# A change to a kernel

A Trainium2 kernel in raw Bass. Each change is traced through the code before it is run; then its result is given, and at the end why.

## The inputs

From the reference program:

~~~python
kernel_name = 'mk_vit_tower_d1_tok_img1024_r4_ebd50e'
~~~

The reference program's inputs, by name, type and shape:

~~~text
x: float32 [64, 3, 256, 256]
L0_tok_scharr: float32 [2, 1, 3, 3]
L0_attn_w: float32 [256]
L0_attn_u: float32 [256]
L0_attn_time_mix_k: float32 [1, 1, 256]
L0_attn_time_mix_v: float32 [1, 1, 256]
L0_attn_time_mix_r: float32 [1, 1, 256]
L0_attn_Wk: float32 [256, 256]
L0_attn_Wv: float32 [256, 256]
L0_attn_Wr: float32 [256, 256]
L0_attn_Wo: float32 [256, 256]
L0_ffn_Wg: float32 [8, 256]
L0_ffn_ln_scale: float32 [8, 256]
L0_ffn_ln_bias: float32 [8, 256]
L0_ffn_W1: float32 [8, 256, 64]
L0_ffn_b1: float32 [8, 64]
L0_ffn_W2: float32 [8, 64, 256]
L0_ffn_b2: float32 [8, 256]
~~~

## The kernel

This version passes the check below. Parts that the changes do not touch are left out, as marked.

~~~python
import concourse.bass as bass
from concourse import mybir
from contextlib import ExitStack
F32 = mybir.dt.float32
F32R = mybir.dt.float32r
BF16 = mybir.dt.bfloat16
ALU = mybir.AluOpType
ACT = mybir.ActivationFunctionType
AXIS_X = mybir.AxisListType.X
GRAY_WEIGHTS = (0.2989, 0.587, 0.114)
LN_EPS = 1e-5
# ... lines 12 to 23 stand in the diff
    def filling(self):
        return isinstance(self.j, int) and UNROLL * self.j + self.u < FFN
    def first(self):
        return isinstance(self.j, int) and UNROLL * self.j + self.u == 0
    def has(self, stage):
        return not isinstance(self.j, int) or 0 <= UNROLL * self.j + self.u - stage < self.pairs
    def buf(self, stage, n=2):
        return (self.u - stage) % n
    def count(self, stage, per_pair, k, back=0):
        v = self.j * (UNROLL * per_pair) + (per_pair * (self.u - stage - back) + k)
        return min(max(0, v), per_pair * self.pairs) if isinstance(v, int) else v
    def dma_count(self, stage, dmas, n=2, back=0):
        v = self.j * (UNROLL // n * 16 * dmas) + 16 * dmas * ((self.u - stage - back) // n + 1)
        return max(0, v) if isinstance(v, int) else v
    def results(self, k, back=0):
        return RESULTS_AHEAD + self.count(FFN, 2, k, back)
def vision_layer(nc, x, scharr, w, u, time_mix_k, time_mix_v, time_mix_r, Wk, Wv, Wr, Wo,
                 Wg, ln_scale, ln_bias, W1, b1, W2, b2, out):
    B, NCOL, T, D = x.shape
    E, _, H = W1.shape
    P = 128
    PAIRS = B // 2
    HALF = T // P
    CH = D // P
    NB = HALF * 2
    NM = E * H // P
    assert T == 256 and D == 256 and NCOL == 3 and E == 8 and E * H == 512
    assert PAIRS % UNROLL == 0 and PAIRS // UNROLL >= 2
# ... lines 52 to 69 stand in the diff
        step_diff = normed
        mixed_hi, mixed_lo = [[sb(f"mixed_{n}_{part}", [P, NB, T], F32R) for n in "kvr"] for part in ("hi", "lo")]
        gap = sb("gap", [P, NB, T])
        v_sb = sb("v_sb", [P, NB, T])
# ... lines 74 to 86 left out
        normed2 = sb("normed2", [P, NB, D])
        normed2_hi = sb("normed2_hi", [P, CH, 2, T], F32R)
        normed2_lo = sb("normed2_lo", [P, CH, 2, T], F32R)
# ... lines 90 to 98 left out
        best = sb("best", [P, NB])
        rank = sb("rank", [P, NB, E])
# ... lines 101 to 109 stand in the diff
        w1_hi, w1_lo = [sb(f"w1_{n}", [P, CH, E * H], F32R) for n in ("hi", "lo")]
        b1_full = sb("b1_full", [P, NM])
        w2_sb = sb("w2_sb", [P, NM, D])
        b2_parts = sb("b2_parts", [P, D], BF16)
        mask_rows = sb("mask_rows", [P, E * H], BF16)
        exp_w = sb("exp_w", [P, CH])
        neg_exp_w = sb("neg_exp_w", [P, CH])
        cap_less_u = sb("cap_less_u", [P, CH])
# ... lines 118 to 127 stand in the diff
        b2_raw = edge[3][:, 2, :]
# ... lines 129 to 141 stand in the diff
        BANK_EDGE, BANK_WO, BANK_K, BANK_V, BANK_R = (0, 1, 2, 3), (4, 5), (6, 7), (0, 1), (7, 0)
        BANK_W = (5, 6, 7, 4)
# ... lines 144 to 159 stand in the diff
        s_normed, s_normed_ps, s_normed_t = sem("normed"), sem("normed_ps"), sem("normed_t")
        s_diff, s_mixed, s_proj_ps = sem("diff"), sem("mixed"), sem("proj_ps")
        s_mixed_hi, s_mixed_lo = sem("mixed_hi_done"), sem("mixed_lo_done")
        s_rwkv_hi, s_rwkv_lo = sem("rwkv_hi_done"), sem("rwkv_lo_done")
        s_v, s_gate = sem("v"), sem("gate")
        s_max, s_gap, s_fresh_arg, s_decay_arg, s_cap_arg, s_exps = [sem(n) for n in (
            "max_done", "gap_done", "fresh_arg", "decay_arg", "cap_arg", "exps")]
        s_den_state, s_den, s_fresh_v, s_num_state = [sem(n) for n in (
            "den_state_done", "den_done", "fresh_v_done", "num_state_done")]
        s_log_den, s_recip, s_bonus_v, s_num, s_gated, s_rwkv = [sem(n) for n in (
# ... lines 170 to 173 left out
        s_shift = sem("shift")
        s_normed_i = (s_normed, s_normed2)
        s_logits_sum = sem("logits_sum")
        s_logits, s_best, s_hits, s_ranked, s_best_rank, s_route, s_route_ps, s_route_t = [sem(n) for n in (
            "logits", "best_done", "hits", "ranked", "best_rank_done", "route", "route_ps", "route_t")]
        s_hidden_ps, s_hidden, s_y_ps, s_result = [sem(n) for n in (
            "hidden_ps", "hidden_done", "y_ps", "result_done")]
        def run_steps(eng, step, setup_before={}):
            for i in range(UNROLL):
# ... lines 183 to 194 stand in the diff
        def _(sp):
            def load_planes(j, c, buf):
                for half in range(HALF):
                    first = j * (UNROLL * 6) + 6 * c
# ... lines 199 to 211 stand in the diff
                     for r, t in zip(ROW_TM, (time_mix_k, time_mix_v, time_mix_r))]
            rows += [(ROW_SCALE, ln_scale.rearrange("e (r c) -> (e r) c", c=P)),
                     (ROW_BIAS, ln_bias.rearrange("e (r c) -> (e r) c", c=P)),
                     (ROW_B1, b1.rearrange("e h -> (e h)").rearrange("(r c) -> r c", c=P))]
# ... lines 216 to 222 stand in the diff
                for ct in range(CH):
                    sp.dma_start(w1_raw[:, ct, :].rearrange("p (e h) -> p e h", e=E),
                                 W1[:, ct * P:(ct + 1) * P, :].rearrange("e p h -> p e h")).then_inc(s_w1_in, 16)
                for i in range(3):
                    sp.dma_start(b2_raw[32 * i:32 * i + E, :], b2).then_inc(s_b2_in, 16)
                sp.dma_start(w_raw[3], Wo.rearrange("(a p) c -> p a c", p=P)).then_inc(s_wo_in, 16)
# ... lines 229 to 256 stand in the diff
                        sp.wait_ge(s_result, at.results(half + 1))
# ... lines 258 to 288 stand in the diff
                pool.memset(t[:, :, 0:1], 0.0)
            for e in range(E):
                pool.memset(descending[:, e:e + 1], float(E - e))
# ... lines 292 to 298 stand in the diff
        def _(dve):
            own = [0]
            def done(ins):
# ... lines 302 to 351 stand in the diff
            def setup_projections():
# ... lines 353 to 359 stand in the diff
                    split_weights(i, 1.0)
                assert own[0] == SETUP_PROJECTIONS
            def setup_first():
# ... lines 363 to 369 left out
            def setup_output_projection():
# ... lines 371 to 375 left out
                for m in range(NM):
                    for i in range(2):
                        rows = slice(64 * i, 64 * i + 64)
                        col = m * E + 2 * m + i
                        ins = dve.tensor_tensor(b1_full[rows, m:m + 1], b1_ps[rows, col:col + 1],
# ... lines 381 to 410 left out
            def residual(half, at):
                dve.wait_ge(s_wo_ps, at.count(PROJ, 2, half + 1))
# ... lines 413 to 432 stand in the diff
                                      AXIS_X, ALU.add).then_inc(s_logits_sum, 1)
                if at.has(EDGE):
                    edge_sum(0, at)
                if at.has(WKV):
                    dve.wait_ge(s_gated, at.count(WKV, 1, 1, back=1))
# ... lines 438 to 440 left out
                if at.has(WKV):
                    dve.wait_ge(s_gap, at.count(WKV, 2, 2, back=1))
# ... lines 443 to 457 left out
                if at.has(FFN):
# ... lines 459 to 475 left out
                    dve.tensor_tensor(groups[:, :, 3, 0:E], rank[:, :, :],
                                      best_rank[:, :].unsqueeze(2).to_broadcast([P, NB, E]),
                                      ALU.not_equal).then_inc(s_route, 1)
                if at.has(PROJ):
                    dve.wait_ge(s_result, at.results(2, back=1))
                    residual(0, at)
                    residual(1, at)
                if at.has(PROJ):
                    dve.wait_ge(s_resid, at.count(PROJ, 2, 2))
                    layer_norm_moments(1, resid[at.buf(PROJ)])
# ... lines 486 to 504 stand in the diff
                    dve.scalar_tensor_tensor(out=neg_shift[:, :], in0=moments[0][:, :, 0], scalar=-1.0,
                                             in1=rstd[0][:, :], op0=ALU.mult, op1=ALU.mult).then_inc(s_shift, 1)
                if at.has(PROJ):
                    dve.wait_ge(s_rstd[1], at.count(PROJ, 1, 1))
                    dve.wait_ge(s_normed2_ps, at.count(PROJ, 2, 2, back=1))
                    for b in range(NB):
# ... lines 511 to 518 stand in the diff
                                           ALU.mult, ALU.add).then_inc(s_den_state, 1)
                    dve.wait_ge(s_v, at.count(WKV, 2, 2))
                    dve.wait_ge(s_den_state, at.count(WKV, 1, 1))
                    dve.tensor_tensor(fresh[:, :, 1:T + 1], fresh[:, :, 1:T + 1], v_sb[:, :, :],
                                      ALU.mult).then_inc(s_fresh_v, 1)
                    dve.wait_ge(s_exps, at.count(WKV, 3, 3))
                    dve.tensor_tensor(den[:, :, :], bonus[:, :, :], den_state[:, :, 0:T],
# ... lines 526 to 533 stand in the diff
                                           ALU.mult, ALU.add).then_inc(s_num_state, 1)
                    dve.wait_ge(s_num_state, at.count(WKV, 1, 1))
# ... lines 536 to 538 left out
                if at.has(PROJ):
                    dve.wait_ge(s_hidden_ps, at.count(FFN, 4, 4))
                    for ct in range(CH):
                        dve.wait_ge(s_normed2_hi, at.count(PROJ, 2, ct + 1))
# ... lines 543 to 545 left out
                if at.has(WKV):
                    dve.wait_ge(s_num, at.count(WKV, 1, 1))
# ... lines 548 to 555 stand in the diff
                        dve.wait_ge(s_y_ps, at.count(FFN, 2, half + 1))
                        dve.tensor_tensor(edge[at.buf(FFN, 4)][:, 2 * half:2 * half + 2, :],
                                          pair_view(bank[BANK_Y[half]]), resid[at.buf(FFN)][:, 2 * half:2 * half + 2, :],
                                          ALU.add).then_inc(s_result, 1)
                if at.has(WKV):
                    dve.wait_ge(s_gated, at.count(WKV, 1, 1))
                    dve.wait_ge(s_recip, at.count(WKV, 1, 1))
                    dve.tensor_tensor(rwkv, bonus[:, :, :], den[:, :, :], ALU.mult).then_inc(s_rwkv, 1)
# ... lines 564 to 580 left out
            def mix(i, at):
                for ct in range(CH):
                    seg = slice(2 * ct, 2 * ct + 2)
                    ins = dve.scalar_tensor_tensor(
# ... lines 585 to 588 left out
            def mixed_rest(i, stage, at):
                dve.wait_ge(s_mixed_hi, at.count(stage, 3, i + 1))
                dve.wait_ge(s_proj_ps, at.count(stage, 6, 2 * i + 2, back=1))
                dve.tensor_tensor(mixed_lo[i][:, :, :], mixed[i], mixed_hi[i][:, :, :].bitcast(F32), ALU.subtract
                                  ).then_inc(s_mixed_lo, 1)
            def flat(t):
# ... lines 595 to 605 stand in the diff
                act.wait_ge(s_moments[i], at.count(stage, 1, 1))
                act.activation(log_var[i][:, :], moments[i][:, :, 1], ACT.Ln, bias=eps[:, i:i + 1],
                               scale=1.0 if i == 0 else 1.0 + LN_EPS).then_inc(s_log_var[i], 1)
                act.wait_ge(s_log_var[i], at.count(stage, 1, 1))
                act.activation(rstd[i][:, :], log_var[i][:, :], ACT.Exp, scale=-0.5).then_inc(s_rstd[i], 1)
# ... lines 611 to 617 stand in the diff
                    act.activation(dst, bank[BANK_EDGE[2 * half + c]][:, :], ACT.Abs).then_inc(s_abs, 1)
# ... lines 619 to 631 stand in the diff
                if at.u == 0:
                    act.preload_act_table_set("natural_log_exp_and_others")
                if at.has(WKV):
                    act.wait_ge(s_mixed_lo, at.count(WKV, 3, 2))
                    copy_v(0, at)
                    act.wait_ge(s_num_state, at.count(WKV, 1, 1, back=1))
# ... lines 638 to 671 left out
                if at.has(EDGE) and (at.has(PROJ) or not at.filling()):
                    reciprocal_std(0, EDGE, at)
                if at.has(PROJ):
# ... lines 675 to 682 stand in the diff
                        act.activation(hidden[:, m, :, :], pair_view(bank[BANK_HIDDEN[m]]), ACT.Gelu,
# ... lines 684 to 687 left out
                if at.has(PROJ):
                    act.wait_ge(s_hidden_ps, at.count(FFN, 4, 4))
                    for ct in range(CH):
                        act.wait_ge(s_normed2_ps, at.count(PROJ, 2, ct + 1))
                        act.activation(normed2_hi[:, ct, :, :], pair_view(bank[BANK_NORMED2[ct]]), ACT.Copy
                                       ).then_inc(s_normed2_hi, 1)
                if at.has(WKV):
# ... lines 695 to 702 stand in the diff
                    act.activation(den[:, :, :], den[:, :, :], ACT.Ln).then_inc(s_log_den, 1)
                    act.wait_ge(s_log_den, at.count(WKV, 1, 1))
                    act.activation(den[:, :, :], den[:, :, :], ACT.Exp, scale=-1.0).then_inc(s_recip, 1)
                if at.has(EDGE):
                    act.wait_ge(s_mixed, at.count(EDGE, 3, 3, back=1))
                    for ct in range(CH):
                        act.wait_ge(s_normed_ps, at.count(EDGE, 2, ct + 1))
                        act.activation(normed_t[:, 2 * ct:2 * ct + 2, 1:T + 1], pair_view(bank[BANK_NORMED[ct]]),
                                       ACT.Copy).then_inc(s_normed_t, 1)
                if at.has(WKV):
                    act.wait_ge(s_wo_ps, at.count(PROJ, 2, 2))
                    act.wait_ge(s_rwkv, at.count(WKV, 1, 1))
                    act.activation(rwkv_hi[:, :, :], rwkv, ACT.Copy).then_inc(s_rwkv_hi, 1)
# ... lines 716 to 718 left out
            def normalise(at):
                act.wait_ge(s_normed_ps, at.count(EDGE, 2, 2, back=1))
                act.wait_ge(s_mixed, at.count(EDGE, 3, 3, back=1))
                act.wait_ge(s_shift, at.count(EDGE, 1, 1))
                for b in range(NB):
# ... lines 724 to 733 stand in the diff
                act.activation(mixed_hi[i][:, :, :], mixed[i], ACT.Copy).then_inc(s_mixed_hi, 1)
# ... lines 735 to 738 left out
            def copy_v(ct, at):
                act.wait_ge(s_proj_ps, at.count(WKV, 6, 3 + ct))
                act.activation(v_sb[:, 2 * ct:2 * ct + 2, :], pair_view(bank[BANK_V[ct]]), ACT.Copy
                               ).then_inc(s_v, 1)
# ... lines 743 to 749 stand in the diff
                for ct in range(CH):
                    for dt in range(CH):
# ... lines 752 to 758 stand in the diff
            for i in range(3):
                ins = transposed_weights(i)
            ins.then_inc(s_pe_setup, 1)
            pe.wait_ge(s_dve_setup, SETUP_CONV)
            def before_projections():
                pe.wait_ge(s_dve_setup, SETUP_PROJECTIONS)
# ... lines 765 to 776 left out
            def before_experts():
                pe.wait_ge(s_w2_in, 16)
                pe.wait_ge(s_cleared, CLEARED_MASK)
            def project(at, i, ct, dst):
                for kt in range(CH):
                    for n, (weights, part) in enumerate(((w_hi, mixed_hi), (w_lo, mixed_hi), (w_hi, mixed_lo))):
                        ins = pe.matmul(dst[:, :], weights[i][:, kt, ct * P:(ct + 1) * P],
                                        part[i][:, 2 * kt:2 * kt + 2, :].rearrange("p i t -> p (i t)"),
                                        start=(kt == 0 and n == 0), stop=(kt == CH - 1 and n == 2))
# ... lines 786 to 793 stand in the diff
                            pe.wait_ge(s_gate, at.count(WKV, 2, 2, back=1))
                        elif n < 3:
# ... lines 796 to 810 stand in the diff
                    project(at, 0, 0, bank[BANK_K[0]])
                    pe.wait_ge(s_gate, at.count(WKV, 2, 1, back=1))
                    if at.has(FFN):
                        pe.wait_ge(s_logits_sum, at.count(FFN, 1, 1))
                    project(at, 0, 1, bank[BANK_K[1]])
                    pe.wait_ge(s_mixed_lo, at.count(WKV, 3, 2))
                    for ct in range(CH):
                        pe.wait_ge(s_abs, at.count(EDGE, 4, ct + 1))
# ... lines 819 to 825 left out
                if at.has(FFN):
                    pe.wait_ge(s_normed2_lo, at.count(FFN, 2, 2))
                    for m in range(NM):
                        ps = bank[BANK_HIDDEN[m]]
# ... lines 830 to 832 left out
                        elif m < 3:
                            pe.wait_ge(s_resid, at.count(PROJ, 2, m))
                        else:
                            pe.wait_ge(s_gap, at.count(WKV, 2, 1))
                        for kt in range(CH):
                            for n, (weights, part) in enumerate(((w1_hi, normed2_hi), (w1_lo, normed2_hi),
                                                                 (w1_hi, normed2_lo))):
                                pe.matmul(ps[:, :], weights[:, kt, m * P:(m + 1) * P],
                                          part[:, kt, :, :].rearrange("p i t -> p (i t)"),
# ... lines 842 to 848 stand in the diff
                                    ins = pe.transpose(route_ps[:, col:col + P], route[:, 2 * half + i, :], ident_bf[:, :])
                            ins.then_inc(s_route_ps, 1)
                        if m == 1:
                            pe.wait_ge(s_route_t, at.count(FFN, 1, 1))
# ... lines 853 to 872 left out
                if at.has(FFN):
                    pe.wait_ge(s_hidden, at.count(FFN, 4, 4))
                    for half in range(HALF):
                        for i in range(2):
                            ps = bank[BANK_Y[half]][:, i * D:(i + 1) * D]
                            rows = slice(half * P, (half + 1) * P)
# ... lines 879 to 889 left out
                if at.has(PROJ):
                    pe.wait_ge(s_normed2_lo, at.count(PROJ, 2, 2))
                    pe.wait_ge(s_gate, at.count(WKV, 2, 1))
                    for half in range(HALF):
                        for i in range(2):
                            rows = slice(half * P, (half + 1) * P)
# ... lines 896 to 901 left out
            def transposed(src, n, ct):
                for i in range(2):
                    for half in range(HALF):
                        col = i * T + half * P
# ... lines 906 to 908 left out
            def output_projection(half, at):
                for i in range(2):
                    for kt in range(CH):
                        for n, (part, weights) in enumerate(((rwkv_hi, w_hi), (rwkv_hi, w_lo), (rwkv_lo, w_hi))):
                            ins = pe.matmul(bank[BANK_WO[half]][:, i * D:(i + 1) * D],
# ... lines 914 to 921 stand in the diff
_OUTS = [((64, 256, 256), 'float32')]
# ... lines 923 to 940 left out
~~~

## The check

Each version is built for the chip and then run in the instruction-level simulator with its race detector on. The run must end, and the outputs must be finite and agree with the reference within bounds. A version can fail by a data race, a semaphore race, a deadlock, NaN or inf, wrong values, a read of memory that it has not written, or a refusal by the build. The simulator fills memory that was never written with NaN and refuses most reads of bytes that still belong to an earlier tile. The race detector takes semaphore waits and drains, with what follows from them, as order. Queue order serves between TensorE's matmuls and transposes, except in the row-tile case below; on another engine it does not order a compute instruction's write after an earlier compute instruction's read, whatever the distance. It also counts as data races, when nothing orders them, two engines on one PSUM bank and 32-partition quadrant, reads included; two matmuls from different row tiles of one tiling mode into one bank and quadrant; and two Pool instructions in which different Q7 cores both read or both write the same 16 partitions, the cores being counted from each operand's start partition. A wait on an engine's compute instruction covers its earlier compute instructions. Most reads of SBUF or PSUM bytes last written under another tensor's name are refused, padding included.

## Change 1, to the kernel above

~~~diff
--- before.py
+++ after.py
@@ -12,12 +12,12 @@
 NEVER = -1e38
 BONUS_CAP = 40.0
 MASK_OUT = -float(2 ** 40)
-GRAY, EDGE, WKV, PROJ, FFN = range(5)
+LOAD, GRAY, EDGE, WKV, PROJ, FFN = range(6)
 RESULTS_AHEAD = 2
 UNROLL = 4
-SETUP_HALO_GRAY, SETUP_HALO, SETUP_IDENT, SETUP_PARAMS = 3, 4, 6, 14
-SETUP_CONV, SETUP_PROJECTIONS, SETUP_EXPERTS, SETUP_ALL = 14, 21, 32, 36
-CLEARED_B2, CLEARED_SHIFT, CLEARED_BUILT_SHIFT, CLEARED_MASK = 1, 2, 5, 8
+SETUP_PARAMS, SETUP_CONV = 7, 7
+SETUP_PROJECTIONS, SETUP_EXPERTS, SETUP_ALL = 14, 25, 29
+CLEARED_B2, CLEARED_IDENT, CLEARED_TAPS, CLEARED_MASK = 1, 3, 7, 10
 class Step:
     def __init__(self, j, u, pairs):
         self.j, self.u, self.pairs = j, u, pairs
@@ -52,18 +52,23 @@
     ROW_W, ROW_U, ROW_TM = 0, 2, (4, 6, 8)
     ROW_SCALE, ROW_BIAS, ROW_B1 = 10, 10 + E * CH, 10 + 2 * E * CH
     ROWS = ROW_B1 + NM
+    ROW_TILE = 32
+    TILES = T // ROW_TILE
+    PITCH = D + 2
+    IMAGE = (T + 2) * PITCH
+    TAPS = 3 * ROW_TILE + 6
+    X_DMAS = 10
     x_planes = x.rearrange("n c h w -> (n c) h w")
-    gray_halo_dram = nc.dram_tensor("gray_halo_dram", [2, P, D + 2], F32).ap()
+    gray_dram = nc.dram_tensor("gray_dram", [2, 2, T + 2, PITCH], F32).ap()
     with ExitStack() as ctx:
         def sb(name, shape, dt=F32):
             return ctx.enter_context(nc.sbuf_tensor(name, shape, dt))
         def sem(name):
             return ctx.enter_context(nc.semaphore(name))
         planes = [sb(f"planes{i}", [P, NB, NCOL, D]) for i in range(2)]
-        gray = sb("gray", [P, NB, D])
-        gray_hi = sb("gray_hi", [P, NB, D + 2], F32R)
-        gray_lo = sb("gray_lo", [P, NB, D + 2], F32R)
-        halo = sb("halo", [P, 2, 2, D], F32R)
+        gray = sb("gray", [P, NB, PITCH])
+        rows_in = sb("rows_in", [P, TILES, 2, D])
+        zero_row = sb("zero_row", [4, PITCH])
         edge = [sb(f"edge{i}", [P, NB, D]) for i in range(4)]
         normed = sb("normed", [P, NB, D])
         normed_t = sb("normed_t", [P, NB, T + 1])
@@ -101,9 +106,8 @@
         best_rank = sb("best_rank", [P, NB])
         ident = sb("ident", [P, P])
         ident_bf = sb("ident_bf", [P, P], BF16)
-        band_hi = sb("band_hi", [P, 6, P], F32R)
-        band_lo = sb("band_lo", [P, 6, P], F32R)
-        band_halo = sb("band_halo", [P, 2 * HALF, P], F32R)
+        taps = sb("taps", [P, 3, ROW_TILE])
+        conv_w = sb("conv_w", [P, 2, ROW_TILE])
         params = sb("params", [P, ROWS])
         w_hi, w_lo = [[sb(f"w_{n}_{p}", [P, CH, D], F32R) for n in "kvro"] for p in ("hi", "lo")]
         wg_parts = sb("wg_parts", [P, CH, 2 * E], F32R)
@@ -118,10 +122,7 @@
         cap = sb("cap", [P, 1])
         eps = sb("eps", [P, 2])
         descending = sb("descending", [P, E])
-        scharr_all = sb("scharr_all", [P, 18])
         scharr_dj = sb("scharr_dj", [P, 6])
-        scharr_hi = sb("scharr_hi", [P, 6], F32R)
-        scharr_lo = sb("scharr_lo", [P, 6], F32R)
         w_raw = [(gate, bonus)[i // 2][:, 2 * (i % 2):2 * (i % 2) + 2, :] for i in range(4)]
         wg_raw = edge[3][0:E, 0, :]
         params_raw = edge[3][0:ROWS, 1, 0:P]
@@ -129,13 +130,7 @@
         b2_rest = edge[3][:, 3, :]
         b2_mid = den_state[:, 0, 0:128].bitcast(BF16)
         w1_raw = hidden[:, 0:2, :, :].rearrange("p a b c -> p a (b c)")
-        halo_planes = v_sb[:, 0:3, :]
-        halo_gray = v_sb[:, 3, :]
-        halo_hi, halo_lo = [t[:, 0, :, :].rearrange("p i t -> p (i t)")[:, 0:D + 2]
-                            for t in (normed2_hi, normed2_lo)]
         w1_scaled = resid[0][:, :, :].rearrange("p (a b) d -> p a (b d)", a=CH)
-        shift = normed2[:, 0:3, 0:P]
-        band = normed[:, 0:3, :].rearrange("p a (b m) -> p (a b) m", b=2)
         bank = [ctx.enter_context(nc.psum_tensor(f"bank{i}", [P, 512], F32)) for i in range(8)]
         logits_parts = bank[7][:, 0:NB * 2 * E].rearrange("p (b e) -> p b e", b=NB)
         route_ps = bank[2][:, 0:256].bitcast(BF16)
@@ -144,16 +139,16 @@
         BANK_HIDDEN, BANK_NORMED2, BANK_Y, BANK_NORMED = (3, 4, 5, 6), (1, 2), (3, 4), (5, 6)
         params_ps, wg_ps, b1_ps = bank[0][:, 0:ROWS], bank[5][:, 0:CH * E], bank[5][:, 64:64 + NM * E]
         planes_in = [sem(f"planes_in{i}") for i in range(2)]
-        s_params_in, s_scharr_in, s_scharr_dj_in = sem("params_in"), sem("scharr_in"), sem("scharr_dj_in")
+        s_params_in, s_scharr_dj_in, s_borders = sem("params_in"), sem("scharr_dj_in"), sem("borders")
         s_wo_in = sem("wo_in")
         s_w_in, s_wg_in, s_w1_in, s_w2_in = sem("w_in"), sem("wg_in"), sem("w1_in"), sem("w2_in")
-        s_b2_in, s_halo_planes_in = sem("b2_in"), sem("halo_planes_in")
+        s_b2_in = sem("b2_in")
         s_cleared, s_built = sem("cleared"), sem("built")
         s_dve_setup, s_act_setup, s_pe_setup = sem("dve_setup"), sem("act_setup"), sem("pe_setup")
-        halo_in = sem("halo_in")
+        gray_out = [sem(f"gray_out{i}") for i in range(2)]
+        s_rows_loaded = sem("rows_loaded")
         stored = [sem(f"stored{i}") for i in range(4)]
-        s_red, s_red_green, s_gray, s_gray_hi, s_gray_lo = [sem(n) for n in (
-            "red", "red_green", "gray_done", "gray_hi_done", "gray_lo_done")]
+        s_red_blue, s_gray = sem("red_blue"), sem("gray_done")
         s_edge_ps, s_abs, s_edge = sem("edge_ps"), sem("abs"), sem("edge_done")
         s_stats, s_moments, s_log_var, s_rstd = [[sem(f"{n}{i}") for i in range(2)] for n in (
             "stats", "moments", "log_var", "rstd")]
@@ -183,12 +178,14 @@
                 if i in setup_before:
                     setup_before[i]()
                 step(Step(0, i, PAIRS))
-            if UNROLL in setup_before:
-                setup_before[UNROLL]()
-            with eng.Fori(1, PAIRS // UNROLL) as j:
+            for i in range(UNROLL):
+                if UNROLL + i in setup_before:
+                    setup_before[UNROLL + i]()
+                step(Step(1, i, PAIRS))
+            with eng.Fori(2, PAIRS // UNROLL) as j:
                 for i in range(UNROLL):
                     step(Step(j, i, PAIRS))
-            for i in range(UNROLL):
+            for i in range(FFN):
                 step(Step(PAIRS // UNROLL, i, PAIRS))
         block = ctx.enter_context(nc.Block())
         @block.sync
@@ -199,13 +196,14 @@
                     src = x_planes[bass.ds(first, 6), half * P:(half + 1) * P, :]
                     sp.dma_start(planes[buf][:, 2 * half:2 * half + 2, :, :].rearrange("p i c w -> p (i c) w"),
                                  src.rearrange("n p w -> p n w")).then_inc(planes_in[buf], 16)
-            for i in range(3):
-                sp.dma_start(halo_planes[:, i, :], x[:, i, P - 1:P + 1, :].rearrange("n r w -> n r w")
-                             ).then_inc(s_halo_planes_in, 16)
-            sp.dma_start(scharr_all[:, :], scharr.rearrange("o i h w -> (o i h w)")
-                         .partition_broadcast(P)).then_inc(s_scharr_in, 16)
-            for i in range(3):
-                sp.dma_start(scharr_dj[32 * i:32 * i + 3, :], scharr.rearrange("o i h w -> w (o i h)"),
+            load_planes(0, 0, 0)
+            for dj in range(3):
+                sp.dma_start(scharr_dj[ROW_TILE * dj:ROW_TILE * (dj + 1), :],
+                             bass.AP(scharr.tensor, dj, [[0, ROW_TILE], [3, 6], [1, 1]]),
+                             allow_slow_non_contiguous=True).then_inc(s_scharr_dj_in, 16)
+            for k in range(2):
+                sp.dma_start(scharr_dj[3 * ROW_TILE + 3 * k:3 * ROW_TILE + 3 * k + 3, :],
+                             bass.AP(scharr.tensor, 0, [[1, 3], [3, 6], [1, 1]]),
                              allow_slow_non_contiguous=True).then_inc(s_scharr_dj_in, 16)
             rows = [(ROW_W, w.rearrange("(r c) -> r c", c=P)), (ROW_U, u.rearrange("(r c) -> r c", c=P))]
             rows += [(r, t.rearrange("a b (r c) -> (a b r) c", c=P))
@@ -216,7 +214,6 @@
             sp.wait_ge(s_cleared, CLEARED_B2)
             for r, src in rows:
                 sp.dma_start(params_raw[r:r + src.shape[0], :], src).then_inc(s_params_in, 16)
-            load_planes(0, 0, 0)
             for src, dst in zip((Wk, Wv, Wr), w_raw):
                 sp.dma_start(dst, src.rearrange("(a p) c -> p a c", p=P)).then_inc(s_w_in, 16)
             def load_later_weights():
@@ -229,28 +226,35 @@
                 sp.dma_start(wg_raw, Wg).then_inc(s_wg_in, 16)
                 sp.dma_start(w2_sb[:, :, :], W2.rearrange("e h d -> (e h) d").rearrange("(m p) d -> p m d", p=P)
                              ).then_inc(s_w2_in, 16)
-            sp.wait_ge(s_cleared, CLEARED_SHIFT)
-            sp.wait_ge(s_dve_setup, SETUP_HALO)
-            for i in range(4):
-                part, rows = i // 2, slice(64 * (i % 2), 64 * (i % 2) + 64)
-                sp.dma_start(gray_halo_dram[part, rows, :], (halo_hi, halo_lo)[part][rows, :].bitcast(F32)
-                             ).then_inc(stored[i], 16)
-            for i in range(4):
-                sp.wait_ge(stored[i], 16)
             sp.wait_ge(s_built, 1)
+            for k in range(2):
+                sp.dma_start(bass.AP(gray_dram.tensor, k * (T + 1) * PITCH, [[IMAGE, 4], [1, PITCH]]),
+                             zero_row[:, :]).then_inc(s_borders, 16)
+            sp.wait_ge(s_borders, 32)
             def step(at):
+                if at.has(LOAD) and not at.first():
+                    sp.wait_ge(s_gray, at.count(LOAD, 1, 1, back=2))
+                    load_planes(at.j, at.u, at.buf(LOAD))
                 if at.has(GRAY):
                     b = at.buf(GRAY)
-                    sp.wait_ge(s_gray, at.count(GRAY, 1, 1, back=2))
-                    if not at.first():
-                        load_planes(at.j, at.u, b)
+                    sp.wait_ge(s_gray, at.count(GRAY, 1, 1))
+                    for half in range(HALF):
+                        dst = gray_dram[b, :, 1 + half * P:1 + (half + 1) * P, :].rearrange("i p w -> p i w")
+                        sp.dma_start(dst, gray[:, 2 * half:2 * half + 2, :]).then_inc(gray_out[b], 16)
                     sp.wait_ge(s_edge_ps, at.count(GRAY, 4, 4, back=1))
-                    for i, part in enumerate((0, 0, 1)):
-                        row = at.j * (UNROLL * 4) + 4 * at.u
-                        src = bass.AP(gray_halo_dram.tensor, part * P * (D + 2) + row * (D + 2),
-                                      [[1, 3], [D + 2, 4], [1, D]])
-                        dst = halo[32 * i:32 * i + 3, :, :, :].bitcast(F32).rearrange("p i r w -> p (i r) w")
-                        sp.dma_start(dst, src).then_inc(halo_in, 16)
+                    sp.wait_ge(gray_out[b], at.dma_count(GRAY, HALF))
+                    for i in range(2):
+                        base = (2 * b + i) * IMAGE
+                        for dj in range(3):
+                            src = bass.AP(gray_dram.tensor, base + PITCH + dj,
+                                          [[PITCH, ROW_TILE], [ROW_TILE * PITCH, TILES], [1, D]])
+                            sp.dma_start(rows_in[ROW_TILE * dj:ROW_TILE * (dj + 1), :, i, :], src
+                                         ).then_inc(s_rows_loaded, 16)
+                        for k in range(2):
+                            src = bass.AP(gray_dram.tensor, base + k * (ROW_TILE + 1) * PITCH,
+                                          [[1, 3], [ROW_TILE * PITCH, TILES], [1, D]])
+                            first = 3 * ROW_TILE + 3 * k
+                            sp.dma_start(rows_in[first:first + 3, :, i, :], src).then_inc(s_rows_loaded, 16)
                 if at.has(FFN):
                     b = at.buf(FFN, 4)
                     for half in range(HALF):
@@ -258,31 +262,37 @@
                         first = at.j * (UNROLL * 2) + 2 * (at.u - FFN)
                         dst = out[bass.ds(first, 2), half * P:(half + 1) * P, :].rearrange("n p w -> p n w")
                         sp.dma_start(dst, edge[b][:, 2 * half:2 * half + 2, :]).then_inc(stored[b], 16)
-            run_steps(sp, step, {1: load_later_weights})
+            run_steps(sp, step, {2: load_later_weights})
             for i in range(4):
-                sp.wait_ge(stored[i], 16 + 16 * HALF * PAIRS // 4)
+                sp.wait_ge(stored[i], 16 * HALF * PAIRS // 4)
         @block.gpsimd
         def _(pool):
             pool.memset(b2_raw, 0.0).then_inc(s_cleared, 1)
-            for t in (halo_hi, halo_lo):
-                pool.memset(t[:, 0:1].bitcast(F32), 0.0)
-                pool.memset(t[:, D + 1:D + 2].bitcast(F32), 0.0)
-            pool.memset(shift, 0.0).then_inc(s_cleared, 1)
-            pool.wait_ge(s_cleared, CLEARED_SHIFT)
+            pool.memset(ident[:, :], 0.0).then_inc(s_cleared, 1)
+            pool.wait_ge(s_cleared, 2)
+            pool.affine_select(out=ident[:, :], in_=ident[:, :], compare_op=ALU.not_equal, fill=1.0,
+                               base=0, pattern=[[-1, P]], channel_multiplier=1).then_inc(s_cleared, 1)
+            pool.memset(taps[:, :, :], 0.0).then_inc(s_cleared, 1)
+            pool.wait_ge(s_cleared, 4)
             for di in range(3):
-                pool.affine_select(out=shift[:, di, :], in_=shift[:, di, :], compare_op=ALU.not_equal, fill=1.0,
-                                   base=1 - di, pattern=[[-1, P]], channel_multiplier=1).then_inc(s_cleared, 1)
+                for dj in range(3):
+                    rows = slice(ROW_TILE * dj, ROW_TILE * (dj + 1))
+                    pool.affine_select(out=taps[rows, di, :], in_=taps[rows, di, :], compare_op=ALU.not_equal,
+                                       fill=1.0, base=1 - di, pattern=[[-1, ROW_TILE]], channel_multiplier=1)
+            pool.memset(taps[3 * ROW_TILE:TAPS, 2, ROW_TILE - 1:ROW_TILE], 1.0).then_inc(s_cleared, 1)
+            pool.wait_ge(s_cleared, 5)
+            pool.memset(taps[3 * ROW_TILE:3 * ROW_TILE + 3, 2, ROW_TILE - 1:ROW_TILE], 0.0).then_inc(s_cleared, 1)
+            pool.memset(taps[3 * ROW_TILE:3 * ROW_TILE + 3, 0, 0:1], 1.0).then_inc(s_cleared, 1)
             pool.memset(mask_rows[:, :], MASK_OUT).then_inc(s_cleared, 1)
-            pool.wait_ge(s_cleared, 6)
+            pool.wait_ge(s_cleared, 8)
             pool.affine_select(out=mask_rows[:, :], in_=mask_rows[:, :], compare_op=ALU.is_ge, fill=0.0,
                                base=96 * H, pattern=[[1, E * H]], channel_multiplier=-H).then_inc(s_cleared, 1)
-            pool.wait_ge(s_cleared, 7)
+            pool.wait_ge(s_cleared, 9)
             pool.affine_select(out=mask_rows[:, :], in_=mask_rows[:, :], compare_op=ALU.is_ge, fill=0.0,
                                base=H - 1 - 96 * H, pattern=[[-1, E * H]], channel_multiplier=H).then_inc(s_cleared, 1)
-            pool.memset(halo[:, :, :, :].bitcast(F32), 0.0)
-            for g in (gray_hi, gray_lo):
-                pool.memset(g[:, :, 0:1].bitcast(F32), 0.0)
-                pool.memset(g[:, :, D + 1:D + 2].bitcast(F32), 0.0)
+            pool.memset(zero_row[:, :], 0.0)
+            pool.memset(gray[:, :, 0:1], 0.0)
+            pool.memset(gray[:, :, D + 1:D + 2], 0.0)
             pool.memset(normed_t[:, :, 0:1], 0.0)
             pool.memset(max_state[:, :, 0:1], NEVER)
             for t in (fresh, decay):
@@ -292,7 +302,6 @@
             pool.memset(cap[:, :], BONUS_CAP)
             pool.memset(eps[:, 0:1], LN_EPS)
             pool.memset(eps[:, 1:2], LN_EPS * LN_EPS)
-            pool.memset(band_halo[:, :, :].bitcast(F32), 0.0)
             pool.memset(b2_parts[:, :], 0.0)
             pool.memset(route[:, :, :], 0.0).then_inc(s_built, 1)
         @block.vector
@@ -302,50 +311,22 @@
                 own[0] += 1
                 ins.then_inc(s_dve_setup, 1)
                 dve.wait_ge(s_dve_setup, own[0])
-            dve.wait_ge(s_halo_planes_in, 48)
-            done(dve.tensor_scalar(halo_gray, halo_planes[:, 0, :], GRAY_WEIGHTS[0], None, ALU.mult))
-            for i in (1, 2):
-                done(dve.scalar_tensor_tensor(out=halo_gray, in0=halo_planes[:, i, :], scalar=GRAY_WEIGHTS[i],
-                                              in1=halo_gray, op0=ALU.mult, op1=ALU.add))
-            dve.wait_ge(s_act_setup, 1)
-            done(dve.tensor_tensor(halo_lo[:, 1:D + 1], halo_gray, halo_hi[:, 1:D + 1].bitcast(F32), ALU.subtract))
-            dve.wait_ge(s_scharr_in, 16)
-            dve.wait_ge(s_scharr_dj_in, 48)
-            dve.wait_ge(s_cleared, CLEARED_BUILT_SHIFT)
-            done(dve.tensor_scalar(scharr_all[:, :], scharr_all[:, :], 0.5, None, ALU.mult))
-            for i in range(3):
-                rows = slice(32 * i, 32 * i + 3)
-                dve.tensor_scalar(scharr_dj[rows, :], scharr_dj[rows, :], 0.5, None, ALU.mult)
-            done(dve.tensor_copy(ident[:, :], shift[:, 1, :]))
-            for i in range(3):
-                rows = slice(32 * i, 32 * i + 3)
-                dve.tensor_copy(scharr_hi[rows, :], scharr_dj[rows, :])
+            dve.wait_ge(s_scharr_dj_in, 80)
+            dve.wait_ge(s_cleared, CLEARED_TAPS)
+            done(dve.tensor_scalar(scharr_dj[0:TAPS, :], scharr_dj[0:TAPS, :], 0.5 * GRAY_WEIGHTS[2], None, ALU.mult))
             done(dve.tensor_copy(ident_bf[:, :], ident[:, :]))
-            for i in range(3):
-                rows = slice(32 * i, 32 * i + 3)
-                dve.tensor_tensor(scharr_lo[rows, :], scharr_dj[rows, :], scharr_hi[rows, :].bitcast(F32),
-                                  ALU.subtract)
             for di in range(3):
                 for c in range(2):
-                    for dj in range(3):
-                        weight = scharr_all[:, 9 * c + 3 * di + dj:9 * c + 3 * di + dj + 1]
-                        b = band[:, 3 * c + dj, :]
-                        if di == 0:
-                            ins = dve.tensor_scalar(b, shift[:, di, :], weight, None, ALU.mult)
-                        else:
-                            ins = dve.scalar_tensor_tensor(out=b, in0=shift[:, di, :], scalar=weight, in1=b,
-                                                           op0=ALU.mult, op1=ALU.add)
+                    weight = scharr_dj[0:TAPS, 3 * c + di:3 * c + di + 1]
+                    if di == 0:
+                        ins = dve.tensor_scalar(conv_w[0:TAPS, c, :], taps[0:TAPS, di, :], weight, None, ALU.mult)
+                    else:
+                        ins = dve.scalar_tensor_tensor(out=conv_w[0:TAPS, c, :], in0=taps[0:TAPS, di, :],
+                                                       scalar=weight, in1=conv_w[0:TAPS, c, :],
+                                                       op0=ALU.mult, op1=ALU.add)
                 done(ins)
-            done(dve.tensor_copy(band_hi[:, :, :], band))
-            done(dve.tensor_tensor(band_lo[:, :, :], band, band_hi[:, :, :].bitcast(F32), ALU.subtract))
             dve.wait_ge(s_built, 1)
-            for half, (col, di) in enumerate(((P - 1, 2), (0, 0))):
-                for c in range(2):
-                    for i, part in enumerate((scharr_hi, scharr_lo, scharr_hi)):
-                        rows = slice(32 * i, 32 * i + 3)
-                        ins = dve.tensor_copy(band_halo[rows, 2 * half + c, col:col + 1],
-                                              part[rows, 3 * c + di:3 * c + di + 1].bitcast(F32))
-            done(ins)
+            done(dve.tensor_copy(best_rank[:, 0:1], cap[:, :]))
             dve.wait_ge(s_pe_setup, 1)
             done(dve.tensor_copy(params[:, :], params_ps))
             assert own[0] == SETUP_CONV
@@ -353,7 +334,7 @@
                 dve.tensor_copy(best[:, 0:1], cap[:, :]).then_inc(s_result, RESULTS_AHEAD)
                 dve.tensor_scalar(cap_less_u[:, :], params[:, ROW_U:ROW_U + CH], -1.0, BONUS_CAP,
                                   ALU.mult, ALU.add)
-                dve.wait_ge(s_act_setup, 2)
+                dve.wait_ge(s_act_setup, 1)
                 done(dve.tensor_scalar(neg_exp_w[:, :], exp_w[:, :], -1.0, None, ALU.mult))
                 dve.wait_ge(s_pe_setup, 2)
                 for i in range(3):
@@ -413,20 +394,24 @@
                 dve.tensor_tensor(resid[at.buf(PROJ)][:, 2 * half:2 * half + 2, :], pair_view(bank[BANK_WO[half]]),
                                   edge[at.buf(PROJ, 4)][:, 2 * half:2 * half + 2, :], ALU.add
                                   ).then_inc(s_resid, 1)
-            def gray_and_blue(at):
-                dve.wait_ge(s_red_green, at.count(GRAY, 1, 1))
-                dve.scalar_tensor_tensor(out=gray[:, :, :], in0=planes[at.buf(GRAY)][:, :, 2, :],
-                                         scalar=GRAY_WEIGHTS[2], in1=gray[:, :, :],
+            def gray_of(at):
+                b = at.buf(GRAY)
+                dve.wait_ge(planes_in[b], at.dma_count(GRAY, HALF))
+                dve.wait_ge(gray_out[1 - b], at.dma_count(GRAY, HALF, back=1))
+                dve.scalar_tensor_tensor(out=gray[:, :, 1:D + 1], in0=planes[b][:, :, 0, :],
+                                         scalar=GRAY_WEIGHTS[0] / GRAY_WEIGHTS[2], in1=planes[b][:, :, 2, :],
+                                         op0=ALU.mult, op1=ALU.add).then_inc(s_red_blue, 1)
+                dve.wait_ge(s_red_blue, at.count(GRAY, 1, 1))
+                dve.scalar_tensor_tensor(out=gray[:, :, 1:D + 1], in0=planes[b][:, :, 1, :],
+                                         scalar=GRAY_WEIGHTS[1] / GRAY_WEIGHTS[2], in1=gray[:, :, 1:D + 1],
                                          op0=ALU.mult, op1=ALU.add).then_inc(s_gray, 1)
-            def gray_rest(at):
-                dve.wait_ge(s_gray_hi, at.count(GRAY, 1, 1))
-                dve.tensor_tensor(gray_lo[:, :, 1:D + 1], gray[:, :, :], gray_hi[:, :, 1:D + 1].bitcast(F32),
-                                  ALU.subtract).then_inc(s_gray_lo, 1)
             def edge_sum(half, at):
                 dve.wait_ge(s_abs, at.count(EDGE, 4, 2 * half + 2))
                 hh = edge[at.buf(EDGE, 4)][:, 2 * half:2 * half + 2, :].rearrange("p i w -> p (i w)")
                 dve.tensor_tensor(hh, hh, abs_a[:, half, :], ALU.add).then_inc(s_edge, 1)
             def step(at):
+                if at.has(GRAY):
+                    gray_of(at)
                 if at.has(FFN):
                     dve.wait_ge(s_logits, at.count(FFN, 1, 1))
                     dve.tensor_reduce(logits[:, :, :], logits_parts.rearrange("p b (n e) -> p b e n", n=2),
@@ -486,19 +471,12 @@
                     dve.wait_ge(s_stats[1], at.count(PROJ, 1, 1))
                 if at.has(EDGE):
                     dve.wait_ge(s_stats[0], at.count(EDGE, 1, 1))
-                if at.has(GRAY):
-                    b = at.buf(GRAY)
-                    dve.wait_ge(s_red, at.count(GRAY, 1, 1))
-                    dve.scalar_tensor_tensor(out=gray[:, :, :], in0=planes[b][:, :, 1, :], scalar=GRAY_WEIGHTS[1],
-                                             in1=gray[:, :, :], op0=ALU.mult, op1=ALU.add).then_inc(s_red_green, 1)
                 if at.has(EDGE):
                     aggregate(0)
                 if at.has(PROJ):
                     aggregate(1)
                 if at.has(WKV):
                     mixed_rest(2, WKV, at)
-                if at.has(GRAY) and at.filling():
-                    gray_and_blue(at)
                 if at.has(EDGE):
                     dve.wait_ge(s_normed, at.count(EDGE, 1, 1, back=1))
                     dve.wait_ge(s_rstd[0], at.count(EDGE, 1, 1))
@@ -511,8 +489,6 @@
                         ins = dve.tensor_scalar(normed2[:, b, :], resid[at.buf(PROJ)][:, b, :],
                                                 moments[1][:, b, 0:1], rstd[1][:, b:b + 1], ALU.subtract, ALU.mult)
                     ins.then_inc(s_normed2, 1)
-                if at.has(GRAY) and not at.filling():
-                    gray_and_blue(at)
                 if at.has(WKV):
                     dve.wait_ge(s_exps, at.count(WKV, 3, 2))
                     dve.tensor_tensor_scan(flat(den_state), flat(decay), flat(fresh), 0.0,
@@ -526,8 +502,6 @@
                                       ALU.add).then_inc(s_den, 1)
                     dve.tensor_tensor(bonus[:, :, :], bonus[:, :, :], v_sb[:, :, :], ALU.mult
                                       ).then_inc(s_bonus_v, 1)
-                if at.has(GRAY) and at.filling():
-                    gray_rest(at)
                 if at.has(WKV):
                     dve.wait_ge(s_fresh_v, at.count(WKV, 1, 1))
                     dve.tensor_tensor_scan(flat(num_state), flat(decay), flat(fresh), 0.0,
@@ -548,8 +522,6 @@
                     dve.wait_ge(s_gate, at.count(WKV, 2, 2))
                     dve.scalar_tensor_tensor(out=bonus[:, :, :], in0=gate[:, :, :], scalar=1.0, in1=bonus[:, :, :],
                                              op0=ALU.add, op1=ALU.mult).then_inc(s_gated, 1)
-                if at.has(GRAY) and not at.filling():
-                    gray_rest(at)
                 if at.has(FFN):
                     dve.wait_ge(s_resid, at.count(FFN, 2, 2))
                     for half in range(HALF):
@@ -595,11 +567,9 @@
                 return t[:, :, :].rearrange("p s t -> p (s t)")
             def pair_view(ps):
                 return ps[:, :].rearrange("p (i w) -> p i w", i=2)
-            run_steps(dve, step, {1: setup_first, 2: setup_output_projection})
+            run_steps(dve, step, {2: setup_first, 3: setup_output_projection})
         @block.scalar
         def _(act):
-            act.wait_ge(s_dve_setup, SETUP_HALO_GRAY)
-            act.activation(halo_hi[:, 1:D + 1], halo_gray, ACT.Copy).then_inc(s_act_setup, 1)
             act.wait_ge(s_dve_setup, SETUP_PARAMS)
             act.activation(exp_w[:, :], params[:, ROW_W:ROW_W + CH], ACT.Exp).then_inc(s_act_setup, 1)
             def reciprocal_std(i, stage, at):
@@ -611,7 +581,7 @@
             def absolute(half, at):
                 b = at.buf(EDGE, 4)
                 act.wait_ge(s_rwkv, at.count(PROJ, 1, 1))
-                act.wait_ge(stored[b], 16 + at.dma_count(FFN, 2, n=4, back=1))
+                act.wait_ge(stored[b], at.dma_count(FFN, HALF, n=4, back=1))
                 for c, dst in enumerate((abs_a[:, half, :], edge[b][:, 2 * half:2 * half + 2, :]
                                          .rearrange("p i w -> p (i w)"))):
                     act.wait_ge(s_edge_ps, at.count(EDGE, 4, 2 * half + c + 1))
@@ -619,13 +589,6 @@
             def step(at):
                 if at.has(EDGE):
                     absolute(0, at)
-                if at.has(GRAY):
-                    b = at.buf(GRAY)
-                    act.wait_ge(planes_in[b], at.dma_count(GRAY, 2))
-                    act.wait_ge(s_gray_lo, at.count(GRAY, 1, 1, back=1))
-                    act.activation(gray[:, :, :], planes[b][:, :, 0, :], ACT.Copy, scale=GRAY_WEIGHTS[0]
-                                   ).then_inc(s_red, 1)
-                if at.has(EDGE):
                     absolute(1, at)
                 if at.has(WKV):
                     mixed_high(2, WKV, at)
@@ -675,8 +638,6 @@
                     reciprocal_std(1, PROJ, at)
                 if at.has(EDGE) and at.filling():
                     normalise(at)
-                if at.has(GRAY) and at.filling():
-                    gray_high(at)
                 if at.has(FFN):
                     for m in range(NM):
                         act.wait_ge(s_hidden_ps, at.count(FFN, 4, m + 1))
@@ -695,8 +656,6 @@
                     gate_of(1, at)
                 if at.has(EDGE) and not at.filling():
                     normalise(at)
-                if at.has(GRAY) and not at.filling():
-                    gray_high(at)
                 if at.has(WKV):
                     act.preload_act_table_set("natural_log_exp_and_others")
                     act.wait_ge(s_den, at.count(WKV, 1, 1))
@@ -724,10 +683,6 @@
                     ins = act.activation(normed[:, b, :], edge[at.buf(EDGE, 4)][:, b, :], ACT.Identity,
                                          bias=neg_shift[:, b:b + 1], scale=rstd[0][:, b:b + 1])
                 ins.then_inc(s_normed, 1)
-            def gray_high(at):
-                act.wait_ge(s_gray, at.count(GRAY, 1, 1))
-                act.wait_ge(s_edge_ps, at.count(GRAY, 4, 4, back=1))
-                act.activation(gray_hi[:, :, 1:D + 1], gray[:, :, :], ACT.Copy).then_inc(s_gray_hi, 1)
             def mixed_high(i, stage, at):
                 act.wait_ge(s_proj_ps, at.count(stage, 6, 2 * i + 2, back=1))
                 act.wait_ge(s_mixed, at.count(stage, 3, i + 1))
@@ -743,7 +698,7 @@
             def pair_view(ps):
                 return ps[:, :].rearrange("p (i w) -> p i w", i=2)
             act.wait_ge(s_dve_setup, SETUP_CONV)
-            run_steps(act, step, {2: lambda: act.wait_ge(s_dve_setup, SETUP_PROJECTIONS)})
+            run_steps(act, step, {3: lambda: act.wait_ge(s_dve_setup, SETUP_PROJECTIONS)})
         @block.tensor
         def _(pe):
             def transposed_weights(i):
@@ -752,7 +707,7 @@
                         ins = pe.transpose(bank[BANK_W[i]][:, ct * D + dt * P:ct * D + (dt + 1) * P],
                                            w_raw[i][:, dt, ct * P:(ct + 1) * P], ident[:, :])
                 return ins
-            pe.wait_ge(s_dve_setup, SETUP_IDENT)
+            pe.wait_ge(s_cleared, CLEARED_IDENT)
             pe.wait_ge(s_params_in, 16 * 8)
             pe.transpose(params_ps, params_raw, ident[0:ROWS, 0:ROWS]).then_inc(s_pe_setup, 1)
             pe.wait_ge(s_w_in, 48)
@@ -786,8 +741,7 @@
                 ins.then_inc(s_proj_ps, 1)
             def step(at):
                 if at.has(EDGE):
-                    pe.wait_ge(s_gray_lo, at.count(EDGE, 1, 1))
-                    pe.wait_ge(halo_in, at.count(EDGE, 48, 48))
+                    pe.wait_ge(s_rows_loaded, at.count(EDGE, 16 * X_DMAS, 16 * X_DMAS))
                     for n in range(2 * HALF):
                         half, c = divmod(n, 2)
                         if n == 0:
@@ -796,15 +750,11 @@
                             pe.wait_ge(s_normed2_lo, at.count(PROJ, 2, n, back=1))
                         else:
                             pe.wait_ge(s_result, at.results(1, back=1))
-                        ps = bank[BANK_EDGE[n]]
-                        for dj in range(3):
-                            for i, (weights, part) in enumerate(((band_hi, gray_hi), (band_lo, gray_hi),
-                                                                 (band_hi, gray_lo))):
-                                pe.matmul(ps[:, :], weights[:, 3 * c + dj, :],
-                                          part[:, 2 * half:2 * half + 2, dj:dj + D],
-                                          start=(dj == 0 and i == 0), stop=False)
-                        pe.matmul(ps[:, :], band_halo[:, 2 * half + c, :], halo[:, :, 1 - half, :],
-                                  start=False, stop=True).then_inc(s_edge_ps, 1)
+                        for q in range(4):
+                            rows = rows_in[0:TAPS, 4 * half + q, :, :].rearrange("p i w -> p (i w)")
+                            ins = pe.matmul(bank[BANK_EDGE[n]][ROW_TILE * q:ROW_TILE * (q + 1), :],
+                                            conv_w[0:TAPS, c, :], rows, start=True, stop=True)
+                        ins.then_inc(s_edge_ps, 1)
                 if at.has(WKV):
                     pe.wait_ge(s_mixed_lo, at.count(WKV, 3, 1))
                     pe.wait_ge(s_normed_t, at.count(WKV, 2, 2))
@@ -842,7 +792,7 @@
                                           start=(kt == 0 and n == 0), stop=False)
                         if m == 0:
                             pe.wait_ge(s_route, at.count(FFN, 1, 1))
-                            pe.wait_ge(s_abs, at.count(EDGE, 4, 3))
+                            pe.wait_ge(s_abs, at.count(EDGE, 4, 4))
                             for i in range(2):
                                 for half in range(HALF):
                                     col = i * T + half * P
@@ -914,8 +864,8 @@
                                             part[:, 2 * kt + i, half * P:(half + 1) * P], weights[3][:, kt, :],
                                             start=(kt == 0 and n == 0), stop=(kt == CH - 1 and n == 2))
                 ins.then_inc(s_wo_ps, 1)
-            run_steps(pe, step, {2: before_projections, 3: lambda: pe.wait_ge(s_dve_setup, SETUP_ALL),
-                                 UNROLL: before_experts})
+            run_steps(pe, step, {3: before_projections, 4: lambda: pe.wait_ge(s_dve_setup, SETUP_ALL),
+                                 5: before_experts})
 _INS = ['x', 'L0_tok_scharr', 'L0_attn_w', 'L0_attn_u', 'L0_attn_time_mix_k', 'L0_attn_time_mix_v',
         'L0_attn_time_mix_r', 'L0_attn_Wk', 'L0_attn_Wv', 'L0_attn_Wr', 'L0_attn_Wo', 'L0_ffn_Wg',
         'L0_ffn_ln_scale', 'L0_ffn_ln_bias', 'L0_ffn_W1', 'L0_ffn_b1', 'L0_ffn_W2', 'L0_ffn_b2']
~~~

### Trace

1. Hunks in order.
- Constants: new stage `LOAD`, so FFN = 5; setup marks 7, 14, 25, 29; `s_cleared` marks 1, 3, 7, 10.
- `ROW_TILE` 32, `TILES` 8, `PITCH` 258, `TAPS` 102; `gray_dram` [2, 2, 258, 258].
- SBUF: `gray` padded; `rows_in`, `zero_row`, `taps`, `conv_w` added; hi/lo, halo, band tensors and aliases removed.
- Semaphores: `s_borders`, `gray_out[2]`, `s_rows_loaded`, `s_red_blue` added.
- `run_steps`: j = 1 unrolled, loop 2..7, five tail steps.
- SP: five `scharr_dj` loads, border stores, gray store, ten `rows_in` loads per pair; `stored` loses its offset 16.
- Pool: builds `ident` and `taps`.
- DVE: builds `conv_w`; `gray_of` opens each step.
- ACT: gray work removed.
- PE: four 32-column matmuls per edge bank; `s_abs` wait 3 becomes 4; hooks shift by one.

2. Space. Removed per partition: 2×4128 + 4096 + 2×3072 + 2048 + 120 = 20664 bytes. Added: 16384 + 1032 + 384 + 256 + 32 = 18088. SBUF use shrinks.

3. Counts. DVE `done`: scharr 1, `ident_bf` 2, three `di` 3 to 5, `best_rank` 6, `params` 7, equal to `SETUP_CONV`. The later marks all drop by 7 (21, 32, 36 to 14, 25, 29). `s_cleared`: b2 1, ident memset 2, ident select 3, taps memset 4, corner memsets 5, 6, 7, mask 8, 9, 10; all four marks match. Five scharr DMAs give 80. One ACT setup increment is gone and the printed wait drops to 1; any other waits on `s_act_setup` would lie in omitted lines.

4. Schedule. `out` has 64 images, so PAIRS = 32. Steps run 0 to 36; FFN of pair 31 is step 36 (j = 8, u = 4), `first` = 64 − 2 = 62. The loop starts at step 8, where FFN holds pair 3 and every stage is live. `absolute` waits `stored[b]` for pair step − 6, four behind the EDGE pair: step 6 gives 32 + 32×((2−6)//4 + 1) = 32, the two stores of pair 0. The final wait is 16×2×8 = 256.

5. Is `planes[b]` overwritten early? `s_gray, at.count(LOAD, 1, 1, back=2)` for pair q is q − 1, which is the gray of pair q − 2, the last reader of that buffer. `gray_of` waits `planes_in[b]`: pair 0 32, pair 2 64, pair 31 (j = 8, u = 0) 512 + 0 = 16 pairs × 32. Closed by those two waits.

6. Is `gray` rewritten during its store? `dve.wait_ge(gray_out[1 - b], at.dma_count(GRAY, HALF, back=1))` gives 0 for pair 0, 32 for pair 1, 32 on `gray_out[1]` for pair 2: the previous pair's two stores. `s_red_blue` orders the two DVE writes, `s_gray` orders the store. Columns 0 and 257 come from Pool memsets before `s_built`, which SP and DVE both wait on.

7. `gray_dram` and `rows_in`. Rows 0 and 257 of all four images are written from `zero_row` and waited at `s_borders` 32. Loads follow `gray_out[b]` at its full count. The store of pair p overwrites what pair p − 2 loaded; the previous SP step waited `s_edge_ps` at 4(p − 2) + 4, the matmuls of pair p − 2, which had waited `s_rows_loaded`. `rows_in` is refilled only after `s_edge_ps` reaches 4p. PE waits 160(p + 1), and no later load is issued until those matmuls end, so only pair p's ten DMAs can meet it. The furthest read is row 33 + 224 = 257, column 2 + 255 = 257, in bounds.

8. Deadlock? SP step s needs DVE's gray of step s and PE's edge of step s. DVE's gray needs only DMAs of SP step s − 1; PE's edge needs the loads of SP step s − 1; `absolute` needs the result stores at the end of SP step s − 1. Each arrow points one step back.

9. Values. Partition 32·dj + r of tile t holds padded row 32t + r + 1 shifted by dj. The select sets r = m + di − 1, so output row m meets padded row 32t + m + di. Missing cases: (m 0, di 0) on partitions 96..98 with row 32t, and (m 31, di 2) on 99..101 with row 32t + 33; the three corner memsets leave exactly these ones. The scharr index is dj + 3(3c + di). Gray is scaled by 1/0.114 and the weights by 0.5×0.114. This assumes the select counts channels from the operand's first partition; the Trainium skill does not say.

10. Matmul operands. K = 102 from partition 0, M = 32, N = 512 fp32, one bank. Outputs start at PSUM partitions 0, 32, 64, 96, positions that the Trainium skill, "TensorE: Matmul & The Clock Gate", lists as valid, although it also notes a quadrant-3 bus restriction; a small build risk stays. By the Trainium skill, "PSUM — Partial Sum Buffer", a starting matmul clears bits only in the quadrants it writes, so four `start=True` groups do not disturb each other. All share one row tile. `conv_w` is covered by `pe.wait_ge(s_dve_setup, SETUP_CONV)`.

11. Pool cores, counted from each operand's start partition. Up to increment 4 every operand spans 128 partitions from 0, so core k keeps partitions 16k to 16k + 15. After `wait_ge(s_cleared, 4)` the selects on rows 0:32, 32:64, 64:96 each use cores 0 and 1 on disjoint ranges; the same range always has the same cores. The memset on 96:102 is core 0 on a further range. `wait_ge(s_cleared, 5)` covers all of these.

12. After that wait come three instructions with no wait between them:
`pool.memset(taps[3 * ROW_TILE:3 * ROW_TILE + 3, 2, ...], 0.0)`, `pool.memset(taps[3 * ROW_TILE:3 * ROW_TILE + 3, 0, 0:1], 1.0)`, `pool.memset(mask_rows[:, :], MASK_OUT)`.
The first two start at partition 96, so core 0 writes the group 96..111. The third starts at 0, so core 6 writes that group. Does anything order them? The next wait is `s_cleared` 8, after the mask memset; the earlier wait at 5 precedes both taps memsets. The Trainium skill, "GPSIMD Engine Reference", warns that consecutive Pool instructions are no barrier between cores. The check counts two Pool instructions in which different cores both write the same 16 partitions, and states no condition on bytes; it counts read pairs too, so overlap of bytes is not its basis. `taps` and `mask_rows` being different tensors therefore does not close the case. This is a data race.

13. Rest of Pool. `zero_row` is core 0 on partitions 0..3, the same core as in the full-height memsets. The waits at 8 and 9 order the mask selects.

14. Weighing. Counts, reuse waits, bounds and arithmetic close. A refusal of the output at partition 96 would come first but is unlikely. The Pool pair in step 12 is unordered on every schedule and occurs in setup, before any pipeline step. It would escape only if the rule were limited to overlapping bytes. The forecast is a data race between the taps corner memsets and the `mask_rows` memset.

Verdict before the run: it fails with a data race (chance of passing: 19 in 100).

### Result

The version failed with a data race.

~~~text
RaceCondition: Serialization hazard (Pool instruction with Q7 core 0 writing SBUF partitions 96-111 then Pool instruction with Q7 core 6 writing SBUF partitions 96-111): the earlier instruction is Pool instruction #21 and engine Pool is only synchronized with Pool instructions through #19 when the current instruction issues; two Q7 cores both reading, or both writing, the same 16 SBUF partitions at the same time can corrupt data and hang the Pool engine (seen on trn2 hardware). Make the Pool engine wait for the earlier instruction's completion before it issues the current one.
Earlier instruction:
I-511 :  PL Memset out=[dt.float32@taps_set+9216:[[96, 3], [1, 1]]] mode=Const constant=1065353216  update:S[cleared]++1
Current instruction:
I-512 :  PL Memset out=[dt.bfloat16@mask_rows_set:[[512, 128], [1, 512]]] mode=Const constant=54144  update:S[cleared]++1
~~~

## Trying a fix

Step 12 of the trace found this fault. Instruction #21 is its second taps corner memset, core 0 at partition 96; the current one is the `mask_rows` memset, core 6. The message's "through #19" is the wait at 5. A wait at 7 before the mask memset covers both corner memsets.

~~~diff
--- before.py
+++ after.py
@@ -284,4 +284,5 @@
             pool.memset(taps[3 * ROW_TILE:3 * ROW_TILE + 3, 2, ROW_TILE - 1:ROW_TILE], 0.0).then_inc(s_cleared, 1)
             pool.memset(taps[3 * ROW_TILE:3 * ROW_TILE + 3, 0, 0:1], 1.0).then_inc(s_cleared, 1)
+            pool.wait_ge(s_cleared, 7)
             pool.memset(mask_rows[:, :], MASK_OUT).then_inc(s_cleared, 1)
             pool.wait_ge(s_cleared, 8)
~~~

The count 7 is reached by the second corner memset alone, so the wait ends and orders both core 0 writes before core 6 starts. No increment or space is added, and marks 8, 9 and 10 stay. Later Pool operands all start at partition 0. The remaining risk is a fault the early stop hid: the column-tiled matmuls at partition 96, the select's channel base, or setup aliases used in left-out lines. A pass is more likely than not. Chance of passing: 77 in 100.

The patched version passed the check.

The run confirms that a completion wait at 7 between the last `taps` memset and the `mask_rows` memset closes the race, and the check found no second fault behind it; the patched version was not run on a chip. The count of 7 takes the increments of both corner memsets, not of the second alone. It cures the fault with a real order. It gives up the overlap of the mask memset on the other cores with the corner memsets on core 0, and nothing of the change. The two corner memsets run on one core, and no other printed place needs mending.

## Why change 1 failed

The rule comes from the check and the message: Q7 cores are counted from each operand's start partition, and two different cores may not both read, or both write, the same 16 partitions unordered, even in different tensors.

In the earlier kernel the mask memset also had no wait directly ahead, but the selects on `shift` before it spanned 128 partitions from 0, so the cores matched.

The message reports corruption and hangs seen on trn2. The run was in the simulator.

The trace in hindsight. Step 12 decided it and holds, and the patched version bears it out.

The results settle step 14's doubt: the rule fires on different tensors with no shared bytes. They also settle step 10's build risk, since the outputs at PSUM partition 96 were built. Step 9 assumed that the select counts channels from the operand's first partition; the patched version keeps those lines and agrees with the reference, in the simulator only.

Step 3 left other `s_act_setup` waits to omitted lines. Step 8's deadlock argument left out SP's printed `s_result` wait, and its closing "Each arrow points one step back" holds, among the needs that step 8 names, only for those met by SP, since the needs of gray and edge that it names for SP are of the same step. The patched run ended without a deadlock.

To carry over. When a change adds or moves a Pool compute instruction, or removes a wait between two, count the Q7 cores from each operand's start partition and compare them with those of every Pool instruction that no wait orders against it, whatever tensor those touch. Where different cores both read, or both write, the same 16 partitions, the later instruction has to be ordered after the earlier one's completion.
